# Splitting the first W1 high-part copy into two column chunks, and reordering the low parts and the first feed-forward product around it

A Trainium2 kernel in raw Bass, reviewed for correctness before it was run.

## The reference

~~~python
import numpy as np
import jax
import jax.numpy as jnp
def _softmax(x, axis=-1):
    return jax.nn.softmax(x, axis=axis)
def _gelu(x):
    return jax.nn.gelu(x, approximate=True)
def _silu(x):
    return jax.nn.silu(x)
def _sigmoid(x):
    return jax.nn.sigmoid(x)
def _layernorm(x, axis=-1, eps=1e-05):
    m = jnp.mean(x, axis=axis, keepdims=True)
    v = jnp.var(x, axis=axis, keepdims=True)
    return (x - m) / jnp.sqrt(v + eps)
def _scatter_add(tgt, idx, src, axis=0):
    return tgt.at[idx].add(src)
def _segment_sum(src, seg, n):
    return jax.ops.segment_sum(src, seg, n)
kernel_name = 'mk_prb_d1_jaxref_r4_2f3741'
def setup_inputs(seed: int=0):
    np.random.seed(seed)
    _w = jnp.asarray
    def _L0_attn_setup():
        import jax, jax.numpy as jnp
        import numpy as np
        B, N, C, H = (8, 1024, 256, 16)
        D = C // H
        EPS = 1e-12
        def _l2norm(x):
            n = jnp.sqrt(jnp.sum(x * x, axis=-1, keepdims=True))
            return x / jnp.maximum(n, EPS)
        key = jax.random.key(seed)
        ks = jax.random.split(key, 5)
        return {'x': jax.random.normal(ks[0], (B, N, C), dtype=jnp.float32), 'qkv_w': jax.random.normal(ks[1], (C, 3 * C), dtype=jnp.float32) * 0.02, 'qkv_b': jax.random.normal(ks[2], (3 * C,), dtype=jnp.float32) * 0.02, 'proj_w': jax.random.normal(ks[3], (C, C), dtype=jnp.float32) * 0.02, 'proj_b': jax.random.normal(ks[4], (C,), dtype=jnp.float32) * 0.02}
    _L0_attn_in = _L0_attn_setup()
    def _L0_ffn_setup():
        import jax, jax.numpy as jnp
        import numpy as np
        HIDDEN = 256
        INTER = 1024
        key = jax.random.key(seed)
        k1, k2, k3, k4, k5 = jax.random.split(key, 5)
        hidden_states = jax.random.normal(k1, (4, 512, HIDDEN), dtype=jnp.float32)
        W1 = jax.random.normal(k2, (HIDDEN, INTER), dtype=jnp.float32) * (1.0 / np.sqrt(HIDDEN))
        b1 = jax.random.normal(k3, (INTER,), dtype=jnp.float32) * 0.02
        W2 = jax.random.normal(k4, (INTER, HIDDEN), dtype=jnp.float32) * (1.0 / np.sqrt(INTER))
        b2 = jax.random.normal(k5, (HIDDEN,), dtype=jnp.float32) * 0.02
        return {'hidden_states': hidden_states, 'W1': W1, 'b1': b1, 'W2': W2, 'b2': b2}
    _L0_ffn_in = _L0_ffn_setup()
    _d = {'L0_attn_x': _L0_attn_in['x'], 'L0_attn_qkv_w': _L0_attn_in['qkv_w'], 'L0_attn_qkv_b': _L0_attn_in['qkv_b'], 'L0_attn_proj_w': _L0_attn_in['proj_w'], 'L0_attn_proj_b': _L0_attn_in['proj_b'], 'L0_ffn_W1': _L0_ffn_in['W1'], 'L0_ffn_b1': _L0_ffn_in['b1'], 'L0_ffn_W2': _L0_ffn_in['W2'], 'L0_ffn_b2': _L0_ffn_in['b2']}
    _x0 = _d['L0_attn_x']
    _d['L0_attn_x'] = jax.random.normal(jax.random.fold_in(jax.random.key(seed), 1), (8, 1024, 256), dtype=_x0.dtype)
    del _x0
    return _d
def reference(L0_attn_x, L0_attn_qkv_w, L0_attn_qkv_b, L0_attn_proj_w, L0_attn_proj_b, L0_ffn_W1, L0_ffn_b1, L0_ffn_W2, L0_ffn_b2):
    def _L0_attn_ref(x, qkv_w, qkv_b, proj_w, proj_b):
        import jax, jax.numpy as jnp
        import numpy as np
        B, N, C, H = (8, 1024, 256, 16)
        D = C // H
        EPS = 1e-12
        def _l2norm(x):
            n = jnp.sqrt(jnp.sum(x * x, axis=-1, keepdims=True))
            return x / jnp.maximum(n, EPS)
        b, n, c = x.shape
        qkv = (x @ qkv_w + qkv_b).reshape(b, n, 3, H, D)
        qkv = jnp.transpose(qkv, (2, 0, 3, 1, 4))
        q, k, v = (qkv[0], qkv[1], qkv[2])
        q = _l2norm(q)
        k = _l2norm(k)
        kv = jnp.einsum('bhnd,bhne->bhde', k, v)
        out = jnp.einsum('bhnd,bhde->bhne', q, kv)
        out = jnp.transpose(out, (0, 2, 1, 3)).reshape(b, n, c)
        return out @ proj_w + proj_b
    def _L0_ffn_ref(hidden_states, W1, b1, W2, b2):
        import jax, jax.numpy as jnp
        import numpy as np
        HIDDEN = 256
        INTER = 1024
        h = jax.nn.relu(jnp.einsum('bsh,hi->bsi', hidden_states, W1) + b1)
        return jnp.einsum('bsi,ih->bsh', h, W2) + b2
    x = L0_attn_x
    xn = _layernorm(x, axis=-1)
    x = x + _L0_attn_ref(xn, L0_attn_qkv_w, L0_attn_qkv_b, L0_attn_proj_w, L0_attn_proj_b) + _L0_ffn_ref(xn, L0_ffn_W1, L0_ffn_b1, L0_ffn_W2, L0_ffn_b2)
    return x
_drawn_inputs = setup_inputs
def setup_inputs(seed=0):
    import zlib
    import numpy as np
    out = dict(_drawn_inputs(seed))
    spreads = {}
    factors = {'L0_attn_proj_b': 6.418, 'L0_ffn_b1': 8.0, 'L0_ffn_b2': 6.418}
    for name, (base, spread) in spreads.items():
        noise = np.random.default_rng([zlib.crc32(name.encode()), seed]).standard_normal(out[name].shape)
        drawn = base * np.exp(spread * noise) if base else spread * noise
        out[name] = jnp.asarray(drawn.astype(out[name].dtype))
    for name, factor in factors.items():
        out[name] = (out[name] * factor).astype(out[name].dtype)
    return out
~~~

## The kernel before

This version passed the check below.

Parts that the change does not touch are left out, as marked.

~~~python
from contextlib import ExitStack
import numpy as np
import concourse.bass as bass
import concourse.mybir as mybir
F32, F32R = mybir.dt.float32, mybir.dt.float32r
ACT = mybir.ActivationFunctionType
ALU = mybir.AluOpType
AXIS = mybir.AxisListType
P = 128
BATCHES, TOKENS, C = 8, 1024, 256
HEADS = 16
D = C // HEADS
INTER = 1024
HALF = TOKENS // 2
TILES = HALF // P
PAIR = 2
PAIRS = TILES // PAIR
KC = C // P
JC = INTER // P
LN_EPS = 1e-5
NORM_EPS = 1e-12
RING = 4
PARTS = JC // 2
AHEAD = 2
BLOCK = 32
GROUPS = P // BLOCK
MOVES = GROUPS * GROUPS
def build(nc, x, qkv_w, qkv_b, proj_w, proj_b, w1, b1, w2, b2, out):
    x_halves = x.rearrange("b (u a p e) c -> (b u) p a (e c)", u=2, a=PAIRS, e=PAIR)
    out_halves = out.rearrange("b (u a p e) c -> (b u) p a (e c)", u=2, a=PAIRS, e=PAIR)
    x_blocked = x.rearrange("b (u f j) (q c) -> (b u) q j f c", u=2, j=BLOCK, q=GROUPS)
    out_blocked = out.rearrange("b (u f j) (q c) -> (b u) q j f c", u=2, j=BLOCK, q=GROUPS)
    ctx = ExitStack()
    with ctx:
        def sb(name, shape, dtype=F32):
            return ctx.enter_context(nc.sbuf_tensor(name, shape, dtype))
        def bank(name):
            return ctx.enter_context(nc.psum_tensor(name, [P, 512], F32))
        def sem(name):
            return ctx.enter_context(nc.semaphore(name))
        w1_hi, w1_lo = (sb(f"w1_{n}", [P, KC, INTER], F32R) for n in ("hi", "lo"))
        w2_hi, w2_lo = (sb(f"w2_{n}", [P, JC, KC, P], F32R) for n in ("hi", "lo"))
        wqk_hi, wqk_lo = (sb(f"wqk_{n}", [P, KC, 2 * C], F32R) for n in ("hi", "lo"))
# ... lines 44 to 52 left out
        xn_hi, xn_lo = (sb(f"xn_{n}", [P, 2, TILES, C], F32R) for n in ("hi", "lo"))
        blocks = sb("blocks", [P, 2, GROUPS, KC, PAIRS, BLOCK, PAIR])
        x_blocks, q_blocks = blocks[:, 0], blocks[:, 1]
        xT_hi, xT_lo = (sb(f"xT_{n}", [P, 2, KC, HALF], F32R) for n in ("hi", "lo"))
        xT_raw = sb("xT_raw", [P, KC, HALF])
        h_hi, h_lo = (sb(f"h_{n}", [P, RING, HALF], F32R) for n in ("hi", "lo"))
# ... lines 59 to 96 left out
              wvp_raw[:].rearrange("p w k n -> p (w k n)").rearrange("p (k n) -> p k n", k=KC)]
        w_bank = [bank(f"w_bank{k}") for k in range(2)]
        v_bank = [bank(f"v_bank{k}") for k in range(2)]
        o_bank = [bank(f"o_bank{k}") for k in range(2)]
        g_bank = bank("g_bank")
        kv_bank = bank("kv_bank")
        last_banks = [w_bank[0], v_bank[1]]
        first_banks = [o_bank, [g_bank, kv_bank]]
        pair_banks = [o_bank, [g_bank, w_bank[1]]]
        w1_sum = v_bank[0]
        w1_raise = [None, kv_bank[:, 0:2 * P], g_bank[:, 2 * P:4 * P], v_bank[1][:, 0:2 * P]]
        second_raise = xn_first[:, 0, :]
        g_banks = [g_bank, kv_bank]
        kv_raw = kv_bank[:].rearrange("p (g w n) -> p g w n", g=KC, w=2)
        x_loaded = [sem(f"x_loaded{u}") for u in range(2)]
        x_first_loaded = sem("x_first_loaded")
        y_loaded = [sem(f"y_loaded{u}") for u in range(2)]
        w1_loaded = [sem(f"w1_loaded{part}") for part in range(PARTS)]
        w2_loaded = [sem(f"w2_loaded{n}") for n in range(3)]
        wqk_loaded, wvp_loaded = sem("wqk_loaded"), sem("wvp_loaded")
        rows_loaded, bias_o_loaded, bias_T_loaded = sem("rows_loaded"), sem("bias_o_loaded"), sem("bias_T_loaded")
        stored = [sem(f"stored{u}") for u in range(2)]
        const_set, ln_eps_set = sem("const_set"), sem("ln_eps_set")
        bias_out_ready, bias_T_ready = sem("bias_out_ready"), sem("bias_T_ready")
        second_raise_copied, w1_second_raised = sem("second_raise_copied"), sem("w1_second_raised")
        w1_raise_ready, qkv_raise_ready = sem("w1_raise_ready"), sem("qkv_raise_ready")
        qkv_rows_loaded = sem("qkv_rows_loaded")
        signs_set, warm_set, raise_rows_cleared = sem("signs_set"), sem("warm_set"), sem("raise_rows_cleared")
        w1_summed, w1_raised, w1_hi_ready, w1_ready = (sem(f"w1_{n}") for n in ("summed", "raised", "hi_ready", "lo_ready"))
        wqk_raised, wqk_hi_ready, wqk_ready = (sem(f"wqk_{n}") for n in ("raised", "hi_ready", "lo_ready"))
        wv_raised = sem("wv_raised")
        w2_hi_ready, w2_ready = sem("w2_hi_ready"), sem("w2_ready")
        wvp_hi_ready, wvp_ready = sem("wvp_hi_ready"), sem("wvp_ready")
        ln_parts_done, ln_sums_done, ln_terms_done = (sem(f"ln_{n}_done") for n in ("parts", "sums", "terms"))
        ln_v_done, ln_y0_done, ln_e1_done, ln_e2_done, ln_rstd_done = (
            sem(f"ln_{n}_done") for n in ("v", "y0", "e1", "e2", "rstd"))
        ln_offset_done, xn_spread = sem("ln_offset_done"), sem("xn_spread")
        xn_done, xn_hi_done, xn_split_done = sem("xn_done"), sem("xn_hi_done"), sem("xn_split_done")
        xn_pair_spread = sem("xn_pair_spread")
        xT_pair_ready, xT_pair_hi_done, xT_pair_lo_done = (sem(f"xT_pair_{n}") for n in ("ready", "hi_done", "lo_done"))
        last_y_set = sem("last_y_set")
        x_transposed, x_moved, xT_ready = sem("x_transposed"), sem("x_moved"), sem("xT_ready")
        xT_hi_done, xT_lo_done = sem("xT_hi_done"), sem("xT_lo_done")
        qk_ready, qk_copied, qk_sq_done, qk_ss_done = (sem(f"qk_{n}") for n in ("ready", "copied", "sq_done", "ss_done"))
        qk_v_done, qk_y0_done, qk_e1_done, qk_e2_done, qk_rn_done = (
            sem(f"qk_{n}_done") for n in ("v", "y0", "e1", "e2", "rn"))
        k_done, q_done = sem("k_done"), sem("q_done")
        k_hi_done, k_lo_done = sem("k_hi_done"), sem("k_lo_done")
        g_done = sem("g_done")
        q_transposed, q_moved = sem("q_transposed"), sem("q_moved")
        qT_hi_done, qT_lo_done = sem("qT_hi_done"), sem("qT_lo_done")
        h_ready, h_done, h_lo_done = (sem(n) for n in ("h_ready", "h_done", "h_lo_done"))
        y_ready = sem("y_ready")
        yT_copied, yT_added, yT_spread = (sem(f"yT_{n}") for n in ("copied", "added", "spread"))
        y_done = sem("y_done")
        g_hi_done, g_rest_done, g_lo_done, kv_ready = (sem(n) for n in ("g_hi_done", "g_rest_done", "g_lo_done", "kv_ready"))
        kv_half_done, kv_sum_done, kv_masked, kv_hi_done, kv_done = (
            sem(n) for n in ("kv_half_done", "kv_sum_done", "kv_masked", "kv_hi_done", "kv_done"))
        m_ready, m_hi_done, m_lo_done = sem("m_ready"), sem("m_hi_done"), sem("m_lo_done")
# ... lines 156 to 165 left out
        def xn_of(s):
            return xn_first[:] if is_second(s) else y_sb[:, 0] if is_third(s) else xn[:]
        def by_tile(columns):
            return columns.rearrange("f (a p b) -> f a b p", a=PAIRS, b=PAIR)
        def in_pairs(columns):
            return columns.rearrange("f (a b p) -> f a b p", a=PAIRS, b=PAIR)
        def by_pair(tiles):
            return tiles.rearrange("p (a e) c -> p a (e c)", a=PAIRS)
        def by_block(rows):
            return rows.rearrange("p t c -> p (t c)").rearrange("p (f c) -> p f c", c=KC * BLOCK)
        def chunk_columns(j):
            return (slice(None), slice(None), slice(j * P, (j + 1) * P))
        def pair_tokens(a):
# ... lines 179 to 199 left out
        def _(sp):
# ... lines 201 to 214 left out
            def load_x(s, u):
                wait(sp, xn_spread if is_third(s) else xn_done, s - 1)
                sp.dma_start(by_pair(x_sb[:, u]), x_halves[s]).then_inc(x_loaded[u], 16)
            def load_y(b, u, last):
# ... lines 219 to 230 left out
            def move(blocks, to, moved):
                by_row = blocks.rearrange("p j k a c b -> p j (k a) (c b)")
                to_pairs = to.rearrange("f k (a n) -> f (k a) n", a=PAIRS)
                run = BLOCK * PAIR
                for g in range(GROUPS):
# ... lines 236 to 258 left out
            def half(b, s, u, last):
# ... lines 260 to 264 left out
                if u == 0:
                    for stored_half in range(2):
                        store_y(b - 1, stored_half)
                if u == (0 if last else 1):
                    if isinstance(b, int) and b == 0:
                        sp.wait_ge(x_transposed, 1)
# ... lines 271 to 286 left out
        def _(pool):
# ... lines 288 to 340 left out
            def opening():
# ... lines 342 to 345 left out
                nc.gpsimd.tensor_tensor(w1_raw[second], w1_raw[second],
                                        second_raise.unsqueeze(1).to_broadcast([P, KC, 2 * P]), ALU.add).then_inc(w1_second_raised, 1)
                pool.wait_ge(w1_ready, 4)
                w2_low(0)
                pool.wait_ge(qkv_rows_loaded, 32)
# ... lines 351 to 378 left out
            def half(b, s, u, last):
                if not last:
                    split_xn(s + 2, u)
                elif u == 0:
                    pool.wait_ge(bias_out_ready, 1)
                    add_last_bias(b)
# ... lines 385 to 390 left out
        def _(act):
            def copy(to, what):
                return nc.scalar.activation(to, what, ACT.Copy)
            def ln_root(s):
# ... lines 395 to 401 left out
            def normalise(s, u):
                wait(act, ln_offset_done, s)
                if is_third(s):
                    act.wait_ge(w1_ready, JC)
                elif isinstance(s, int) and s == 3:
                    act.wait_ge(xT_ready, KC)
                    act.wait_ge(xn_split_done, TILES)
                elif not is_second(s):
                    wait(act, x_transposed, s - 2)
                    wait(act, xn_split_done, TILES * s)
# ... lines 412 to 423 left out
            def xn_high(s, u):
                wait(act, xn_done, s + 1)
                wait(act, g_done, s - 1)
                copy(xn_hi[:, u], xn_of(s)).then_inc(xn_hi_done, 1)
            def xT_high_pair(a, k):
                if a == 0:
                    act.wait_ge(xT_pair_ready, k + 1)
                else:
                    act.wait_ge(xT_ready, k + 1)
                to, transposed = xT_hi[:, 0, k, pair_tokens(a)], pair_banks[a][k][:, 0:PAIR * P]
                if k == 0:
                    done = nc.scalar.activation(to, transposed, ACT.Identity, bias=ident[:, 0:1])
                else:
                    done = copy(to, transposed)
                done.then_inc(xT_pair_hi_done if a == 0 else xT_hi_done, 1)
            def xT_high_first(s, u, k):
                wait(act, xT_ready, KC * s + k + 1)
                copy(xT_hi[:, u, k, :], first_banks[u][k][:]).then_inc(xT_hi_done, 1)
            def xT_high(s, u):
                wait(act, x_moved, 16 * MOVES * (s - 1))
                for k in range(KC):
                    copy(in_pairs(xT_hi[:, u, k, :]), by_tile(xT_raw[:, k, :])).then_inc(xT_hi_done, 1)
            def qk_out(s, u, t):
                wait(act, qk_ready, TILES * s + t + 1)
                wait(act, qk_ss_done, TILES * s + t - 1)
                nc.scalar.activation(qk_sq[:, t % 2, :], v_bank[t % 2][:], ACT.Square).then_inc(qk_sq_done, 1)
                if t == 0:
                    wait(act, q_transposed, s - 1)
                    wait(act, k_lo_done, s - 1)
                    if is_first(s):
                        act.wait_ge(wqk_ready, 1)
                    elif is_second(s):
                        act.wait_ge(w2_ready, PARTS)
                copy(qk[u][:, t, :], v_bank[t % 2][:]).then_inc(qk_copied, 1)
            def qk_root(s):
                wait(act, qk_v_done, s + 1)
                nc.scalar.activation(qk_y0[:], qk_v[:], ACT.Abs_reciprocal_sqrt).then_inc(qk_y0_done, 1)
            def k_high(s, u):
                wait(act, k_done, s + 1)
                wait(act, g_done, s)
                copy(k_hi, qk[u][:, :, C:2 * C]).then_inc(k_hi_done, 1)
            def h_high(s, j):
                wait(act, h_ready, JC * s + j + 1)
                nc.scalar.activation(h_hi[:, j % RING, :], w_bank[j % 2][:], ACT.Relu).then_inc(h_done, 1)
            def qT_high(s, u):
                wait(act, q_moved, 16 * MOVES * (s + 1))
                for k in range(KC):
                    copy(in_pairs(qT_hi[:, u, k, :]), by_tile(q_raw[u][:, k, :])).then_inc(qT_hi_done, 1)
            def yT_out(b, u, k):
                if u == 0:
                    wait(act, y_ready, KC * b + k + 1)
                else:
                    wait(act, o_ready, 2 * KC * b + KC + k + 1)
                wait(act, yT_spread, KC * (2 * b + u - 2) + k + 1)
                nc.scalar.activation(by_tile(yT[u][:, k, :]), in_pairs(o_bank[k][:]), ACT.Identity,
                                     bias=bias_T[:, k:k + 1]).then_inc(yT_copied, 1)
            def g_high(b):
                wait(act, g_done, 2 * b + 2)
                for k in range(KC):
                    copy(g_hi[:, k, :], g_banks[k][:, 0:C]).then_inc(g_hi_done, 1)
            def m_high(b):
                wait(act, m_ready, b + 1)
                copy(m_hi[:], by_chunk(g_bank[:].rearrange("p (g n) -> p g n", g=KC))).then_inc(m_hi_done, 1)
            def w1_high(part):
                cols = part_columns(part)
                if part == 0:
                    act.wait_ge(w1_summed, 1)
                    raised_part = w1_sum[:].rearrange("p (k n) -> p k n", k=KC)
                elif part == 1:
                    act.wait_ge(w1_second_raised, 1)
                    raised_part = w1_raw[cols]
                else:
                    act.wait_ge(w1_raised, part - 1)
                    raised_part = w1_raw[cols]
                copy(w1_hi[cols], raised_part).then_inc(w1_hi_ready, 1)
            def w2_high(part):
                rows = part_rows(part)
                act.wait_ge(w2_loaded[min(part, 2)], 16)
                copy(w2_hi[rows], by_chunk(w2_raw[rows])).then_inc(w2_hi_ready, 1)
            for row, of_w1 in enumerate((b1.rearrange("(o n) -> o n", o=1), w1[0:1, :])):
                act.dma_start(raise_rows[raise_row + row:raise_row + row + 1, :], of_w1).then_inc(rows_loaded, 16)
            act.wait_ge(const_set, 2)
            nc.scalar.activation(unread[:], positive[:], ACT.Abs_reciprocal_sqrt)
            act.wait_ge(ln_eps_set, 1)
            act.wait_ge(const_set, 4)
            ln_root(0)
            act.wait_ge(w1_raise_ready, 1)
            copy(second_raise, w1_raise[1]).then_inc(second_raise_copied, 1)
            w1_high(0)
            xT_high_pair(0, 0)
            xT_high_pair(0, 1)
            xT_high_pair(1, 0)
            xT_high_pair(1, 1)
            w1_high(1)
            w2_high(0)
            h_high(0, 0)
            raise_first()
            def opening():
                h_high(0, 1)
                h_high(0, 2)
                w1_high(2)
                w2_high(1)
                w1_high(3)
                h_high(0, 3)
                act.wait_ge(wqk_raised, 1)
                copy(wqk_hi[:], wqk_raw).then_inc(wqk_hi_ready, 1)
                h_high(0, 4)
                ln_root(1)
                qk_out(0, 0, 0)
                normalise(1, 1)
                qk_out(0, 0, 1)
                w2_high(2)
                w2_high(3)
                xn_high(0, 0)
                ln_root(2)
                h_high(0, 5)
                xT_high_first(1, 1, 0)
                xT_high_first(1, 1, 1)
                qk_out(0, 0, 2)
                qk_out(0, 0, 3)
                normalise(2, 0)
                h_high(0, 6)
                qk_root(0)
# ... lines 547 to 562 left out
            def half(b, s, u, last):
# ... lines 564 to 606 left out
                if ahead:
                    h_high(s + 1, 1)
                    if u == 0:
                        yT_out(b, 0, 0)
                        yT_out(b, 0, 1)
                else:
                    qT_high(s, u)
                if not last and not is_second(s):
# ... lines 615 to 630 left out
        def _(dve):
# ... lines 632 to 644 left out
            def row_stats(s, b, u):
                first = is_first(s)
                if first:
                    wait(dve, x_first_loaded, 16)
                else:
                    wait(dve, x_loaded[u], 16 * (b + 1))
                for t in range(TILES):
# ... lines 652 to 655 left out
            def moments(s):
                wait(dve, ln_parts_done, s + 1)
                if isinstance(s, int):
                    for t in range(TILES):
                        done = nc.vector.bn_aggr(ln_moments[:, t, :], ln_parts[:, t, :])
                        if t >= TILES - 2:
                            done.then_inc(ln_terms_done if t < TILES - 1 else ln_sums_done, 1)
                    wait(dve, ln_terms_done, s + 1)
                    wait(dve, ln_sums_done, s + 1)
# ... lines 665 to 676 left out
                wait(dve, ln_terms_done, s + 1)
                nc.vector.tensor_tensor(ln_v[:], ln_m2[:], ln_dif[:], ALU.add).then_inc(ln_v_done, 1)
                wait(dve, ln_v_done, s + 1)
            def spread(s):
                wait(dve, xn_spread if is_second(s) else xn_done, s)
                refine(s, ln_v[:], ln_y0[:], ln_e[:], ln_rstd[:],
                      ln_y0_done, ln_e1_done, ln_e2_done, ln_rstd_done)
                nc.vector.scalar_tensor_tensor(ln_offset[:], ln_mean, -1.0, ln_rstd[:], ALU.mult,
                                               ALU.mult).then_inc(ln_offset_done, 1)
            def normalise_first():
                refine(0, ln_v[:], ln_y0[:], ln_e[:], ln_rstd[:],
                      ln_y0_done, ln_e1_done, ln_e2_done, ln_rstd_done)
                for a in range(PAIRS):
                    for t in range(a * PAIR, (a + 1) * PAIR):
                        done = nc.vector.tensor_scalar(xn[:, t, :], x_sb[:, 0, t, :], ln_mean[:, t:t + 1],
                                                       ln_rstd[:, t:t + 1], ALU.subtract, ALU.mult)
                    done.then_inc(xn_pair_spread if a == 0 else xn_spread, 1)
            def raised(weights, by):
                return nc.vector.tensor_tensor(weights, weights, by.unsqueeze(1).to_broadcast(list(weights.shape)), ALU.add)
            def raise_w1(part):
                dve.wait_ge(w1_raise_ready, part)
                dve.wait_ge(w1_loaded[part], 16)
                raised(w1_raw[part_columns(part)], w1_raise[part]).then_inc(w1_raised, 1)
            def w1_low(part):
                cols = part_columns(part)
                dve.wait_ge(w1_hi_ready, part + 1)
                less(w1_lo[cols], w1_raw[cols], w1_hi[cols]).then_inc(w1_ready, 2)
            def w1_low_chunk(j):
                cols = chunk_columns(j)
                dve.wait_ge(w1_hi_ready, 1)
                less(w1_lo[cols], w1_sum[:].rearrange("p (k n) -> p k n", k=KC)[cols], w1_hi[cols]).then_inc(w1_ready, 1)
            def transpose_blocks(to, token_major, done):
                for a in range(PAIRS):
                    pair = token_major[:, a * PAIR:(a + 1) * PAIR, :].rearrange("p b (k j c) -> p b k j c", k=KC, c=BLOCK)
                    last = nc.vector.transpose(to[:, :, :, a].rearrange("p j k c b -> p b k j c"), pair)
                last.then_inc(done, 1)
            def transpose_x(s):
                wait(dve, xn_done, s + 1)
                wait(dve, x_moved, 16 * MOVES * (s - 2))
                transpose_blocks(x_blocks, xn_of(s), x_transposed)
            def transpose_q(s, u):
                wait(dve, q_done, s + 1)
                wait(dve, q_moved, 16 * MOVES * s)
                transpose_blocks(q_blocks, qk[u][:, :, 0:C], q_transposed)
            def xT_low_pair(a, k):
                dve.wait_ge(xT_pair_hi_done if a == 0 else xT_hi_done, k + 1)
                to, high = (t[:, 0, k, pair_tokens(a)] for t in (xT_lo, xT_hi))
                transposed = pair_banks[a][k][:, 0:PAIR * P]
                if k == 0:
                    done = nc.vector.scalar_tensor_tensor(to, transposed, ident[:, 0:1], high.bitcast(F32), ALU.add, ALU.subtract)
                else:
                    done = less(to, transposed, high)
                done.then_inc(xT_pair_lo_done if a == 0 else xT_lo_done, 1)
            def xT_low_first(s, u, k):
                wait(dve, xT_hi_done, KC * s + k + 1)
                less(xT_lo[:, u, k, :], first_banks[u][k][:], xT_hi[:, u, k, :]).then_inc(xT_lo_done, 1)
            def xT_low(s, u):
                for k in range(KC):
                    wait(dve, xT_hi_done, KC * s + k + 1)
                    less(in_pairs(xT_lo[:, u, k, :]), by_tile(xT_raw[:, k, :]), in_pairs(xT_hi[:, u, k, :])).then_inc(xT_lo_done, 1)
            def sum_squares(s, t):
                wait(dve, qk_sq_done, TILES * s + t + 1)
# ... lines 739 to 755 left out
            def qT_low(s, u):
                wait(dve, qT_hi_done, KC * (s + 1))
                to, high = (t[:, u].rearrange("f k (a b p) -> f (k a) b p", a=PAIRS, b=PAIR) for t in (qT_lo, qT_hi))
                less(to, q_raw[u].rearrange("f k (a p b) -> f (k a) b p", a=PAIRS, b=PAIR), high).then_inc(qT_lo_done, 1)
            def h_low(s, j):
                r = j % RING
# ... lines 762 to 786 left out
            def add_attention(b, k, last):
                wait(dve, o_ready, (2 * b * KC) + k + 1)
                wait(dve, yT_copied, KC * 2 * b + k + 1)
                to = by_tile(yT[0][:, k, :])
                nc.vector.tensor_tensor(to, in_pairs((last_banks if last else v_bank)[k][:]), to, ALU.add).then_inc(yT_added, 1)
            def spread_y(b, u, k):
                if u == 0:
                    wait(dve, yT_added, KC * b + k + 1)
                else:
                    wait(dve, yT_copied, KC * (2 * b + 1) + k + 1)
                if k == 0:
                    wait(dve, y_done, TILES * (2 * b + u - 1))
                rows = y_rows[:, u].rearrange("p t c -> p (t c)").rearrange("p (f c k) -> p k f c", c=BLOCK, k=KC)
                nc.vector.transpose(rows[:, k], yT[u][:, k, :].rearrange("p (f j) -> p f j", j=BLOCK)).then_inc(yT_spread, 1)
            def add_rows(b):
                dve.wait_ge(y_loaded[0], 16 * GROUPS * (b + 1))
                dve.wait_ge(yT_spread, KC * (2 * b + 1))
                nc.vector.tensor_tensor(y_sb[:, 0], y_sb[:, 0], y_rows[:, 0], ALU.add).then_inc(y_done, 1)
            def add_last(b):
                dve.wait_ge(last_y_set, 1)
                for n, (begin, stop, bank_of) in enumerate(((0, 2, o_bank[0]), (2, 3, o_bank[1]), (3, 4, v_bank[0]))):
                    dve.wait_ge(o_ready, 2 * KC * b + KC + n + 1)
                    tiles = y_sb[:, 1, begin:stop, :].rearrange("p t (m k) -> p t m k", k=KC)
                    by_channel = bank_of[:, 0:(stop - begin) * C].rearrange("p (t k m) -> p t m k", k=KC, m=P)
                    nc.vector.tensor_tensor(tiles, by_channel, tiles, ALU.add).then_inc(last_o_done, 1)
            nc.vector.memset(warm, 0.0).then_inc(warm_set, 1)
            nc.vector.memset(raise_rows[0:raise_row], 0.0).then_inc(raise_rows_cleared, 1)
            variance(0, 0, 0)
            normalise_first()
            dve.wait_ge(const_set, 4)
            xT_low_pair(0, 0)
            xT_low_pair(0, 1)
            w1_low_chunk(0)
            xT_low_pair(1, 0)
            xT_low_pair(1, 1)
            w1_low_chunk(1)
            w1_low(1)
            h_low(0, 0)
            def opening():
                h_low(0, 1)
                raise_w1(2)
                raise_w1(3)
                h_low(0, 2)
                w1_low(2)
                dve.wait_ge(qkv_raise_ready, 1)
                dve.wait_ge(wqk_loaded, 16)
                raised(wqk_raw, qkv_raise[:, 0:2 * C]).then_inc(wqk_raised, 1)
                h_low(0, 3)
                dve.wait_ge(wqk_hi_ready, 1)
                less(wqk_lo[:], wqk_raw, wqk_hi[:]).then_inc(wqk_ready, 1)
                row_stats(1, 0, 1)
                moments(1)
                spread(1)
                w1_low(3)
                dve.wait_ge(qkv_raise_ready, 2)
                dve.wait_ge(wvp_loaded, 32)
                raised(wv_raw, qkv_raise[:, 2 * C:3 * C]).then_inc(wv_raised, 1)
                h_low(0, 4)
                variance(2, 1, 0)
                sum_squares(0, 0)
                sum_squares(0, 1)
                h_low(0, 5)
# ... lines 849 to 873 left out
            def half(b, s, u, last):
# ... lines 875 to 905 left out
                if ahead:
                    sum_squares(s + 1, 1)
                else:
                    mask_kv(b)
                h_low(s, 6)
# ... lines 911 to 930 left out
                if ahead:
                    h_low(s + 1, 1)
                    divide(1, 1 - u, k_done)
                else:
                    qT_low(s, u)
            def end(b, last):
                if last:
                    for k in range(KC):
                        add_attention(b, k, last)
                        spread_y(b, 0, k)
                else:
                    for k in range(KC):
                        add_attention(b, k, last)
# ... lines 944 to 953 left out
        def _(pe):
# ... lines 955 to 962 left out
            def raise_first_part():
                sums = [w1_sum[:, k * 2 * P:(k + 1) * 2 * P] for k in range(KC)]
                for k in range(KC):
                    nc.tensor.matmul(sums[k], raise_signs[0:raise_row + 2], raise_rows[:, 0:2 * P],
# ... lines 967 to 969 left out
                for k in range(KC):
                    done = nc.tensor.matmul(sums[k], ident[:], w1_raw[:, k, 0:2 * P],
                                            start=False, stop=k == KC - 1, skip_group_check=True)
                done.then_inc(w1_summed, 1)
            def transpose_pair(a):
                pe.wait_ge(xn_pair_spread if a == 0 else xn_spread, 1)
                for k in range(KC):
                    for e in range(PAIR):
                        done = nc.tensor.transpose(pair_banks[a][k][:, tile(e)], xn[:, a * PAIR + e, k * P:(k + 1) * P],
                                                   ident[:])
                    done.then_inc(xT_pair_ready if a == 0 else xT_ready, 1)
            def transpose_x(s, u):
                wait(pe, xn_done, s + 1)
# ... lines 983 to 985 left out
                                                   ident[:])
                    done.then_inc(xT_ready, 1)
            def query_key(s, u, t, batch=0):
                if t < 2 and u == 1:
                    wait(pe, yT_added, KC * batch - 1 + t)
                if t == 0:
                    if is_first(s):
                        pe.wait_ge(wqk_ready, 1)
                    wait(pe, xT_hi_done, KC * (s + 1))
                    wait(pe, xT_lo_done, KC * (s + 1))
                wait(pe, qk_copied, TILES * s + t - 1)
                for k in range(KC):
                    done = product(v_bank[t % 2][:],
                                   (xT_hi[:, u, k, tile(t)], xT_lo[:, u, k, tile(t)]),
                                   (wqk_hi[:, k, :], wqk_lo[:, k, :]), k == 0, k == KC - 1)
                done.then_inc(qk_ready, 1)
            def ffn_up(s, u, j):
                if is_first(s):
                    wait(pe, w1_ready, j + 1)
                wait(pe, h_lo_done, JC * s + j - 1)
                for k in range(KC):
                    done = product(w_bank[j % 2][:],
                                   (w1_hi[:, k, tile(j)], w1_lo[:, k, tile(j)]),
                                   (xT_hi[:, u, k, :], xT_lo[:, u, k, :]), k == 0, k == KC - 1)
                done.then_inc(h_ready, 1)
            def ffn_up_first():
                def part(k, a, weights, of, first=False, last=False):
                    return nc.tensor.matmul(w_bank[0][:, pair_tokens(a)], weights[:, k, tile(0)], of[:, 0, k, pair_tokens(a)],
                                            start=first, stop=last, skip_group_check=True)
                pe.wait_ge(w1_hi_ready, 1)
                for k in range(KC):
                    pe.wait_ge(xT_pair_hi_done, k + 1)
                    part(k, 0, w1_hi, xT_hi, first=k == 0)
                for k in range(KC):
                    pe.wait_ge(xT_pair_lo_done, k + 1)
                    part(k, 0, w1_hi, xT_lo)
                for k in range(KC):
                    pe.wait_ge(xT_hi_done, k + 1)
                    part(k, 1, w1_hi, xT_hi)
                pe.wait_ge(w1_ready, 1)
                for a in range(PAIRS):
                    for k in range(KC):
                        part(k, a, w1_lo, xT_hi)
                for k in range(KC):
                    pe.wait_ge(xT_lo_done, k + 1)
                    done = part(k, 1, w1_hi, xT_lo, last=k == KC - 1)
                done.then_inc(h_ready, 1)
            def chunks(columns):
                return columns.rearrange("p k m -> p (k m)")
            def ffn_down(s, batch, u, j, last=False):
                if is_first(s):
                    wait(pe, w2_ready, j // 2 + 1)
                wait(pe, h_lo_done, JC * s + j + 1)
                r = j % RING
                if last and u == 1:
                    ffn_down_last(s, batch, j)
                    return
                for k in range(KC):
                    if j == 0:
                        wait(pe, yT_copied, KC * (2 * batch + u - 1) + k + 1)
                    done = product(o_bank[k][:], (w2_hi[:, j, k, :], w2_lo[:, j, k, :]),
                                   (h_hi[:, r, :], h_lo[:, r, :]), j == 0, j == JC - 1 and u == 0, shared=True)
                    if j == JC - 1 and u == 0:
                        done.then_inc(y_ready, 1)
            def ffn_down_last(s, batch, j):
                r = j % RING
                if j == 0:
                    wait(pe, qk_copied, TILES * (s + 1))
                for t in range(TILES):
                    if j == 0 and t % 2 == 0:
                        wait(pe, yT_copied, KC * 2 * batch + 1 + t // 2)
                    apart = t == TILES - 1
                    to = v_bank[0][:, 0:C] if apart else o_bank[t // 2][:, (t % 2) * C:(t % 2 + 1) * C]
                    product(to, (h_hi[:, r, tile(t)], h_lo[:, r, tile(t)]),
                            (chunks(w2_hi[:, j]), chunks(w2_lo[:, j])), j == 0 and (apart or t % 2 == 0), False, shared=True)
# ... lines 1061 to 1102 left out
            def attend_last(b):
                wait(pe, qT_lo_done, 2 * b + 2)
                for t in range(TILES):
                    to = v_bank[0][:, 0:C] if t == TILES - 1 else o_bank[t // 2][:, (t % 2) * C:(t % 2 + 1) * C]
                    for g in range(KC):
                        done = product(to, (qT_hi[:, 1, g, tile(t)], qT_lo[:, 1, g, tile(t)]),
# ... lines 1109 to 1127 left out
            def opening():
                for j in range(JC):
                    if j + AHEAD < JC:
                        ffn_up(0, 0, j + AHEAD)
                    else:
                        ffn_up(1, 1, j + AHEAD - JC)
                    ffn_down(0, 0, 0, j)
# ... lines 1135 to 1149 left out
            def half(b, s, u, last):
                ahead = not (last and u == 1)
                for j in range(JC):
                    if j + AHEAD < JC:
                        ffn_up(s, u, j + AHEAD)
                    elif ahead:
                        ffn_up(s + 1, 1 - u, j + AHEAD - JC)
                    ffn_down(s, b, u, j, last)
# ... lines 1158 to 1168 left out
                    if j == 5 and ahead:
                        query_key(s + 1, 1 - u, 3, b)
                    if j == (4 if ahead else 3) and u == 1:
                        if isinstance(b, int) and b == 0:
                            pe.wait_ge(wvp_ready, 2)
                        key_value(b)
                    if j == (6 if ahead else 4) and u == 1:
                        project(b)
            def end(b, last):
# ... lines 1178 to 1184 left out
INPUTS = {"L0_attn_x": "x", "L0_attn_qkv_w": "qkv_w", "L0_attn_qkv_b": "qkv_b", "L0_attn_proj_w": "proj_w",
          "L0_attn_proj_b": "proj_b", "L0_ffn_W1": "w1", "L0_ffn_b1": "b1", "L0_ffn_W2": "w2", "L0_ffn_b2": "b2"}
def kernel(**inputs):
# ... lines 1188 to 1191 left out
    for name, short in INPUTS.items():
        arrays[short] = np.ascontiguousarray(inputs[name])
        tensors[short] = nc.dram_tensor(short, arrays[short].shape, mybir.dt.from_np(arrays[short].dtype),
                                        kind="ExternalInput").ap()
    tensors["out"] = nc.dram_tensor("out", arrays["x"].shape, F32, kind="ExternalOutput").ap()
# ... lines 1197 to 1199 left out
~~~

## The change

The first feed-forward product needs only the first 128 columns of W1, so the rounded high part of W1's first 256 columns is now copied out of PSUM in two chunks. Chunk 0 goes ahead of the four transposed-x copies and signals a new semaphore, `w1_first_hi_ready`; chunk 1 follows those copies and makes the first increment of `w1_hi_ready`. VectorE forms the chunk 0 low part before its own transposed-x work. TensorE then starts earlier and uses the W1 low part for token pair 0 before pair 1 is ready.

~~~diff
--- before.py
+++ after.py
@@ -122,8 +122,9 @@
         w1_raise_ready, qkv_raise_ready = sem("w1_raise_ready"), sem("qkv_raise_ready")
         qkv_rows_loaded = sem("qkv_rows_loaded")
         signs_set, warm_set, raise_rows_cleared = sem("signs_set"), sem("warm_set"), sem("raise_rows_cleared")
         w1_summed, w1_raised, w1_hi_ready, w1_ready = (sem(f"w1_{n}") for n in ("summed", "raised", "hi_ready", "lo_ready"))
+        w1_first_hi_ready = sem("w1_first_hi_ready")
         wqk_raised, wqk_hi_ready, wqk_ready = (sem(f"wqk_{n}") for n in ("raised", "hi_ready", "lo_ready"))
         wv_raised = sem("wv_raised")
         w2_hi_ready, w2_ready = sem("w2_hi_ready"), sem("w2_ready")
         wvp_hi_ready, wvp_ready = sem("wvp_hi_ready"), sem("wvp_ready")
@@ -485,18 +486,19 @@
                 wait(act, m_ready, b + 1)
                 copy(m_hi[:], by_chunk(g_bank[:].rearrange("p (g n) -> p g n", g=KC))).then_inc(m_hi_done, 1)
             def w1_high(part):
                 cols = part_columns(part)
-                if part == 0:
-                    act.wait_ge(w1_summed, 1)
-                    raised_part = w1_sum[:].rearrange("p (k n) -> p k n", k=KC)
-                elif part == 1:
+                if part == 1:
                     act.wait_ge(w1_second_raised, 1)
                     raised_part = w1_raw[cols]
                 else:
                     act.wait_ge(w1_raised, part - 1)
                     raised_part = w1_raw[cols]
                 copy(w1_hi[cols], raised_part).then_inc(w1_hi_ready, 1)
+            def w1_high_chunk(j, ready):
+                act.wait_ge(w1_summed, 1)
+                chunk = chunk_columns(j)
+                copy(w1_hi[chunk], w1_sum[:].rearrange("p (k n) -> p k n", k=KC)[chunk]).then_inc(ready, 1)
             def w2_high(part):
                 rows = part_rows(part)
                 act.wait_ge(w2_loaded[min(part, 2)], 16)
                 copy(w2_hi[rows], by_chunk(w2_raw[rows])).then_inc(w2_hi_ready, 1)
@@ -508,13 +510,14 @@
             act.wait_ge(const_set, 4)
             ln_root(0)
             act.wait_ge(w1_raise_ready, 1)
             copy(second_raise, w1_raise[1]).then_inc(second_raise_copied, 1)
-            w1_high(0)
+            w1_high_chunk(0, w1_first_hi_ready)
             xT_high_pair(0, 0)
             xT_high_pair(0, 1)
             xT_high_pair(1, 0)
             xT_high_pair(1, 1)
+            w1_high_chunk(1, w1_hi_ready)
             w1_high(1)
             w2_high(0)
             h_high(0, 0)
             raise_first()
@@ -702,9 +705,9 @@
                 dve.wait_ge(w1_hi_ready, part + 1)
                 less(w1_lo[cols], w1_raw[cols], w1_hi[cols]).then_inc(w1_ready, 2)
             def w1_low_chunk(j):
                 cols = chunk_columns(j)
-                dve.wait_ge(w1_hi_ready, 1)
+                dve.wait_ge(w1_first_hi_ready if j == 0 else w1_hi_ready, 1)
                 less(w1_lo[cols], w1_sum[:].rearrange("p (k n) -> p k n", k=KC)[cols], w1_hi[cols]).then_inc(w1_ready, 1)
             def transpose_blocks(to, token_major, done):
                 for a in range(PAIRS):
                     pair = token_major[:, a * PAIR:(a + 1) * PAIR, :].rearrange("p b (k j c) -> p b k j c", k=KC, c=BLOCK)
@@ -813,11 +816,11 @@
             nc.vector.memset(raise_rows[0:raise_row], 0.0).then_inc(raise_rows_cleared, 1)
             variance(0, 0, 0)
             normalise_first()
             dve.wait_ge(const_set, 4)
+            w1_low_chunk(0)
             xT_low_pair(0, 0)
             xT_low_pair(0, 1)
-            w1_low_chunk(0)
             xT_low_pair(1, 0)
             xT_low_pair(1, 1)
             w1_low_chunk(1)
             w1_low(1)
@@ -1011,22 +1014,23 @@
             def ffn_up_first():
                 def part(k, a, weights, of, first=False, last=False):
                     return nc.tensor.matmul(w_bank[0][:, pair_tokens(a)], weights[:, k, tile(0)], of[:, 0, k, pair_tokens(a)],
                                             start=first, stop=last, skip_group_check=True)
-                pe.wait_ge(w1_hi_ready, 1)
+                pe.wait_ge(w1_first_hi_ready, 1)
                 for k in range(KC):
                     pe.wait_ge(xT_pair_hi_done, k + 1)
                     part(k, 0, w1_hi, xT_hi, first=k == 0)
+                pe.wait_ge(w1_ready, 1)
+                for k in range(KC):
+                    part(k, 0, w1_lo, xT_hi)
                 for k in range(KC):
                     pe.wait_ge(xT_pair_lo_done, k + 1)
                     part(k, 0, w1_hi, xT_lo)
                 for k in range(KC):
                     pe.wait_ge(xT_hi_done, k + 1)
                     part(k, 1, w1_hi, xT_hi)
-                pe.wait_ge(w1_ready, 1)
-                for a in range(PAIRS):
-                    for k in range(KC):
-                        part(k, a, w1_lo, xT_hi)
+                for k in range(KC):
+                    part(k, 1, w1_lo, xT_hi)
                 for k in range(KC):
                     pe.wait_ge(xT_lo_done, k + 1)
                     done = part(k, 1, w1_hi, xT_lo, last=k == KC - 1)
                 done.then_inc(h_ready, 1)
~~~

## The check

The check is the build for the chip, then a run in the instruction-level simulator with its race detector on. The run must end, and the outputs must be finite and agree with the reference within bounds. The ways it can end:

A. it passes
B. a data race: two accesses to the same memory (SBUF, PSUM or DRAM) that nothing orders, a PSUM bank conflict among them
C. a semaphore race: a wait that different increments can meet, or an increment or clear that is not ordered with a wait and can change what the wait sees
D. deadlock or hang: instructions wait on each other for ever, whether the build finds the cycle, the simulator stops, or the run times out
E. NaN or inf turns up in an output or on the way
F. wrong values: finite, but they differ from the reference by more than the check allows
G. a read of memory that was never written or still holds another tile's data, or an access out of bounds
H. the build refuses the kernel: no space, an operand or instruction that the hardware rules do not allow, or a check of the builder such as low-precision accumulation
I. the chip stops the program with an error

## The review, before the run

**Semaphore counts.** `w1_high_chunk(0, w1_first_hi_ready)` makes the only increment of the new semaphore. Its two waiters, `ffn_up_first` and `w1_low_chunk(0)`, ask for 1.

`w1_hi_ready` still goes 1 (chunk 1), 2 (part 1), 3, 4, so `w1_low(part)` waiting for `part + 1` stays right. `w1_ready` still goes 1, 2, 4, 6, 8, all from VectorE. Each count has one producing engine and nothing is cleared, so no semaphore race is visible.

**Deadlock.** VectorE now stops for chunk 0 before `xT_low_pair(0, 0)`. Chunk 0 needs `w1_summed`, `w1_raise_ready` and `ln_root(0)`, none of which needs VectorE work later than `normalise_first()`. The old ACT order already put `w1_high(0)` before every `xT_high_pair`, so the sum cannot depend on those copies. ACT chunk 1 needs the pair 1 transposes, which wait only for `xn_spread` in the shown code. No cycle found.

**w1_hi and w1_lo.** TensorE's `tile(0)` reads columns 0 to 127, which chunk 0 covers. `ffn_up(0, 0, 1)` waits for `w1_ready` of 2. That follows `w1_low_chunk(1)`, which waited for ACT chunk 1, so columns 128 to 255 are ordered. ACT writing chunk 1 while others read chunk 0 touches disjoint columns. The old version already had such disjoint strided traffic between part 1 and `tile(0)`.

**Accumulation in w_bank[0].** One start, on pair 0 with k = 0, clears the bank's written bits. The first pair 1 product has no start and overwrites clear columns. Each half still gets hi·hi, lo·hi and hi·lo over two k; only the order changes. The last product carries stop and signals `h_ready`. Numerics are safe.

**Shapes.** `chunk_columns(j)` gives [128, 2, 128] on both `w1_hi` and the rearranged sum, the same slice that `w1_low_chunk` already used.

**Reuse of other banks.** `w_bank[1]` is rewritten after `w1_ready` reaches 2, and `xT_low_pair(1, 1)` still precedes that. `o_bank` is rewritten after `h_lo_done`, which comes later still.

**The sum bank, v_bank[0]: least trusted.** `w1_sum = v_bank[0]` is one 2 KiB bank holding both k halves and both chunks. It used to have one ACT read, which completed before VectorE read it twice. The order is now ACT chunk 0, VectorE chunk 0 in `w1_low_chunk(0)`, ACT chunk 1, VectorE chunk 1.

The first pair is ordered by `w1_first_hi_ready` and the last by `w1_hi_ready`. Nothing orders VectorE chunk 0 with ACT chunk 1. Between its two chunks ACT waits only for `xT_pair_ready` and `xT_ready`. Both come from TensorE transposes that depend on `normalise_first()`, which is before `w1_low_chunk(0)` on VectorE. ACT never waits for `w1_ready`, `xT_pair_lo_done` or `xT_lo_done` before chunk 1.

The columns are disjoint and both accesses are reads, so no value is at risk by address. They do share one bank and all four partition quadrants. The Trainium skill's PSUM page says that ACT and VectorE reads of one bank and quadrant collide, even at disjoint columns.

In time they probably miss each other. VectorE needs about (120 + 256) / 0.96 ≈ 390 ns. ACT first makes four 256-column copies at about (172 + 256) / 1.2 ≈ 357 ns each. If VectorE starts late, at `xn_spread`, ACT still has the two pair 1 copies and their transposes ahead of it.

A check of actual overlap would therefore pass, while a check by happens-before order with bank granularity would report it. In the shown code, other same-bank ACT and VectorE reads are chained by a semaphore, so the earlier pass does not show that unordered reads are tolerated. A wait on `w1_ready` of 1 in ACT before chunk 1 would close it.

Chances: A 39, B 55, C 1, D 2, E 0, F 1, G 1, H 1, I 0.

Forecast: B.

## The result

The version failed with a data race.

~~~text
PsumBankConflict: PSUM bank conflict (core 0): Activation READ(v_bank0) and the earlier DVE READ(v_bank0) both use PSUM bank 2, partitions 0-31, and nothing orders them: the earlier instruction is DVE instruction #19 and engine Activation is only synchronized with DVE instructions through #18. Two engines may not access one 2048-byte PSUM bank within the same 32-partition quadrant at the same time, reads included and whether or not their bytes overlap (here partitions 0-127 on DVE and 0-127 on Activation): the bank is one single-ported RAM per partition and the hardware does not arbitrate. On trn2 the NEFF runs to completion and NRT reports TRAINIUM_NC_ERROR_TYPE_PSUM_COLLISION (NRT_EXEC_COMPLETED_WITH_ERR, code 1004), a colliding read can return corrupted data and a colliding Activation or DVE write is mostly dropped; measured for every pairing of a PE write, an Activation read or write and a DVE read or write in one block, clean across quadrants and across banks. Order the two with a semaphore wait, or put them on different banks. (neuron-cc's scheduler fences such pairs, in a pass concourse does not run; Tile serializes the accesses to each PSUM bank.)
Prior Instruction I-1286 : DVE TensorTensor wait:S[w1_first_hi_ready]>=1 out=[dt.float32r@w1_lo_set:[[2048, 128], [1024, 2], [1, 128]]] in=[dt.float32@v_bank0_set:[[512, 128], [256, 2], [1, 128]], dt.float32@w1_hi_set:[[2048, 128], [1024, 2], [1, 128]]] op=AluOpType.subtract  update:S[w1_lo_ready]++1
Current Instruction I-741 : ACT Activation wait:S[w1_summed]>=1 out=[dt.float32r@w1_hi_set+128:[[2048, 128], [1024, 2], [1, 128]]] in=[dt.float32@v_bank0_set+128:[[512, 128], [256, 2], [1, 128]], 0, 1, 0] func=ActivationFunctionType.Copy  update:S[w1_hi_ready]++1
~~~

## The repair

A later version passed the same check. Against the failing version:

~~~diff
--- before.py
+++ after.py
@@ -490,18 +490,20 @@
                 if part == 1:
                     act.wait_ge(w1_second_raised, 1)
                     raised_part = w1_raw[cols]
                 else:
                     act.wait_ge(w1_raised, part - 1)
                     raised_part = w1_raw[cols]
                 copy(w1_hi[cols], raised_part).then_inc(w1_hi_ready, 1)
             def w1_high_chunk(j, ready):
                 act.wait_ge(w1_summed, 1)
+                if j:
+                    act.wait_ge(w1_ready, j)
                 chunk = chunk_columns(j)
                 copy(w1_hi[chunk], w1_sum[:].rearrange("p (k n) -> p k n", k=KC)[chunk]).then_inc(ready, 1)
             def w2_high(part):
                 rows = part_rows(part)
                 act.wait_ge(w2_loaded[min(part, 2)], 16)
                 copy(w2_hi[rows], by_chunk(w2_raw[rows])).then_inc(w2_hi_ready, 1)
             for row, of_w1 in enumerate((b1.rearrange("(o n) -> o n", o=1), w1[0:1, :])):
                 act.dma_start(raise_rows[raise_row + row:raise_row + row + 1, :], of_w1).then_inc(rows_loaded, 16)
             act.wait_ge(const_set, 2)
~~~

## Why

`w1_sum = v_bank[0]` is one 2 KiB PSUM bank. It holds the raised first 256 columns of W1 for both k, and two engines read it out: ScalarE to make `w1_hi`, VectorE to make `w1_lo`.

Before the change ScalarE read this sum once, in `w1_high(0)`. Both VectorE reads waited for that single copy through `dve.wait_ge(w1_hi_ready, 1)`. One increment therefore put ScalarE's only read of the sum before both of VectorE's.

The change split the ScalarE read with `w1_high_chunk(0, w1_first_hi_ready)` and `w1_high_chunk(1, w1_hi_ready)`. It also gave VectorE's first read its own wait, `w1_first_hi_ready if j == 0 else w1_hi_ready`. The sum in the bank now has four reads:

1. ScalarE chunk 0.
2. VectorE chunk 0, after `w1_first_hi_ready` reaches 1.
3. ScalarE chunk 1.
4. VectorE chunk 1, after `w1_hi_ready` reaches 1.

Semaphores join 1 to 2 and 3 to 4. ScalarE's program order puts 1 before 3. Nothing joins 2 and 3.

ScalarE chunk 1 waits for `w1_summed`, already met, and comes after the four `xT_high_pair` copies. Those wait for `xT_pair_ready` and `xT_ready`, which TensorE raises after transposes that need `xn_pair_spread` and `xn_spread`. VectorE makes those increments in `normalise_first()`, before `w1_low_chunk(0)`. ScalarE therefore knows of VectorE's progress only up to a point short of read 2.

The tool says the same: "the earlier instruction is DVE instruction #19 and engine Activation is only synchronized with DVE instructions through #18". That #18 is the last `tensor_scalar` of `normalise_first()` fits, but left-out lines prevent a full count.

The printed operands confirm the pair. VectorE reads `v_bank0_set` and ScalarE reads `v_bank0_set+128`, each as two runs of 128 columns 256 apart. The columns are disjoint, but bank and partitions are the same, and the rule covers "reads included and whether or not their bytes overlap".

The repair is the pair of lines `if j:` and `act.wait_ge(w1_ready, j)`. For chunk 1 it waits for `w1_ready` of 1, and the first increment of that semaphore comes from `w1_low_chunk(0)` itself. Read 2 therefore completes before read 3, and the four reads form one chain.

This cures the fault, since the two reads can no longer overlap. It adds no cycle: `w1_low_chunk(0)` itself waits for ScalarE chunk 0, which stands earlier in ScalarE's order, and the VectorE work before it through `normalise_first()` was already needed by the transposes that ScalarE's pair copies wait for. For chunk 0 the condition skips the wait, which for `j` of 0 would order nothing. The repair diff holds nothing else.

The rest of the change played no part in the report: the reordered products in `ffn_up_first`, the counts of `w1_ready`, and the single accumulation group in `w_bank[0]`. The repaired version keeps them and passes.

The evidence does not settle whether the two reads overlapped in simulated time. The message reports missing order, not simultaneity. It also does not show what the new wait costs ScalarE.

## On a chip

It could do harm: the Trainium skill's PSUM page records that ScalarE and VectorE reads overlapping in one bank and quadrant raise a collision error, with colliding reads mostly returning wrong data, even at disjoint columns. Here that would put wrong values into `w1_hi` or `w1_lo`. Whether these two reads would actually coincide depends on timing that no run above shows.

## The review in hindsight

The review was right, and the deciding step was listing the four reads of `v_bank[0]` in order and asking what joins each to the next: "Nothing orders VectorE chunk 0 with ACT chunk 1." It then traced ScalarE's waits between its two chunks back to VectorE increments that precede `w1_low_chunk(0)`. The tool's "only synchronized with DVE instructions through #18" states that same gap.

It also named the later repair, a wait on `w1_ready` of 1 before chunk 1.

The review estimated that the reads "probably miss each other" in time and left open whether the check asks for overlap or for order; its forecast stood at 55 against 39 for a pass. The estimate was not tested by the run and had no bearing on the check, which asked for order rather than overlap.

## What to carry to other kernels

When one read of a PSUM bank is split so that two engines take turns on it, list every access to the bank and find a semaphore for each neighbouring pair on different engines. A wait that covered the whole read may cover only one part after the split. Reads and disjoint columns count too, because the conflict is per bank and 32-partition quadrant. A semaphore the other engine already raises on finishing its part can close the gap, as `w1_ready` did here.
